# A change to a kernel

A Trainium2 kernel in raw Bass. Each change is traced through the code before it is run; then its result is given, and at the end why.

## The inputs

From the reference program:

~~~python
kernel_name = 'mk_vit_tower_cls_d1_tok_img256_r4_7a7680'
~~~

The reference program's inputs, by name, type and shape:

~~~text
x: float32 [8, 64, 64, 64]
cls_tok: float32 [1, 1, 64]
L0_tok_conv1_w: float32 [16, 64]
L0_tok_conv1_b: float32 [16]
L0_tok_bn_gamma: float32 [16]
L0_tok_bn_beta: float32 [16]
L0_tok_bn_mean: float32 [16]
L0_tok_bn_var: float32 [16]
L0_tok_conv2_w: float32 [9, 16]
L0_tok_conv2_b: float32 [9]
L0_attn_W_Q: float32 [64, 64]
L0_attn_W_K: float32 [64, 64]
L0_attn_W_V: float32 [64, 64]
L0_ffn_attention_mask: float32 [8, 1, 1, 1024]
L0_ffn_wr: float32 [64, 1]
L0_ffn_br: float32 [1]
L0_ffn_w1: float32 [64, 256]
L0_ffn_b1: float32 [256]
L0_ffn_w2: float32 [256, 64]
L0_ffn_b2: float32 [64]
~~~

## The kernel

This version passes the check below. Parts that the changes do not touch are left out, as marked.

~~~python
from contextlib import ExitStack
import concourse.bass as bass
import numpy as np
from concourse import mybir
B, C, H, W = 8, 64, 64, 64
NPAIR = B // 2
CR = C // 4
TAPS = 9
SEQ = C * H + 1
D = W
CH = C * H // 128
HID = 4 * D
GAMMA = 0.96875
SCALE_BASE = 512.0
EPS = 1e-5
TOPK = max(1, int(0.5 * SEQ)) - 1
HS, WS = 5, 16
WB = W // WS
NG = -(-H // HS)
PR, PC = HS + 2, WS + 2
YROW = CR + 1
ROWS_PER_CONV = 512 // W
NCONV = H // ROWS_PER_CONV
NSLOT = CH // 2
NFILL = CH // 4
NQ = CH // 2
NB = HID // 64
LQ, CQ = 4, CH // 4
LR, CP = 8, CH // 8
COLS = CH + 1
VRING, QRING, PRING = 4, 3, 8
CONST = {}
def _layout():
    at = 0
    for name, n in (("ident", 128), ("cmask", 128), ("tri", 128), ("ones", 128), ("ymask", 64),
                    ("tmask", HS * WS), ("sel", 3 * PR * PC), ("blocks", 128),
                    ("rep", 27), ("spread", 128), ("valid", 2 * COLS), ("digits", 6),
                    ("onerow", 1)):
        CONST[name] = (at, at + n)
        at += n
    return at
NCONST = _layout()
def small_constants():
    c = np.zeros((128, NCONST), np.float32)
    def put(name, rows, a):
        s, e = CONST[name]
        c[:rows, s:e] = a.reshape(rows, e - s)
# ... lines 48 to 75 left out
    put("rep", TAPS, np.tile(np.eye(TAPS), 3))
# ... lines 77 to 88 left out
    put("digits", 128, np.tile(np.arange(1.0, 4.0), (128, 2)))
# ... lines 90 to 105 left out
def vit_tower(nc, x, cls_tok, conv1_w, conv1_b, bn_gamma, bn_beta, bn_mean, bn_var, conv2_w, conv2_b,
# ... lines 107 to 109 left out
    ALU, ACT, AX = mybir.AluOpType, mybir.ActivationFunctionType, mybir.AxisListType
    with ExitStack() as ctx:
        def sb(name, shape, dt=fp32):
            return ctx.enter_context(nc.sbuf_tensor(name, shape, dt))
        def sem(name):
            return ctx.enter_context(nc.semaphore(name))
        h_dram = nc.dram_tensor("h_scratch", [B, C * H * W], fp32, kind="Internal").ap()
        cst = sb("cst", [128, NCONST])
        def const(name, rows=128):
            s, e = CONST[name]
            return cst[0:rows, s:e]
# ... lines 121 to 131 left out
        brt = sb("brt", [128, 1])
        bn5 = sb("bn5", [CR, 5])
        c1w = sb("c1w", [CR, C])
        c2t = sb("c2t", [TAPS, YROW])
        c2rep = sb("c2rep", [TAPS, 128])
        c2bd = sb("c2bd", [27, 128])
        bnp = sb("bnp", [128, 5])
        bns = sb("bns", [128, 4])
        w1_conv = sb("w1_conv", [128, 128])
        gen_w = sb("gen_w", [128, 2, 3, PR * PC])
        ones_b = sb("ones_b", [128, 128], bf16)
        tri_b = sb("tri_b", [128, 128], bf16)
        half = sb("half", [128, 2 * CQ])
        xblk = sb("xblk", [128, WB, H + 2, PC])
        scores = sb("scores", [128, 2, 512])
        y_raw = scores
        y3 = sb("y3", [128, H, W])
        patch = sb("patch", [128, 2, WB, 128])
        taps = sb("taps", [128, 2, 2, HS, W])
        strip = sb("strip", [128, 4, HS, W])
        X = sb("X", [128, 2, CH, D])
        xn = sb("xn", [128, CH, 2, D])
        base = sb("base", [128, 2, CH, D])
        yraw = sb("yraw", [128, 2, CH, D])
        xT = sb("xT", [128, CH, 128])
        sq = sb("sq", [128, CH, D])
        st = sb("st", [128, LQ, 5, 2 * CQ])
        def quarter(a, q):
            return a[:, CQ * q:CQ * q + CQ, :, :].rearrange("p c u d -> p u c d") if a is xn \
                else a[:, :, CQ * q:CQ * q + CQ, :]
        def piece(a, r):
            return a[:, :, CP * r:CP * r + CP, :]
        def squares(kind, q):
            if kind:
                return quarter(yraw, q)
            return sq[:, 2 * CQ * (q % 2):2 * CQ * (q % 2) + 2 * CQ, :].rearrange("p (u c) d -> p u c d", u=2)
        def stat(q, n):
            return st[:, q, n, :].rearrange("p (u c) -> p u c", u=2)
        def each_feature(a):
            return a.unsqueeze(3).broadcast_to([128, 2, CQ, D])
# ... lines 172 to 175 left out
        V = sb("V", [128, VRING, 2, 128])
        QKT = sb("QKT", [128, QRING, 2, 2, 128])
        RT = scores[:, :, :].rearrange("p r (u c n) -> p r u c n", u=2, c=2)
        P = sb("P", [128, PRING, 2, D])
# ... lines 180 to 203 left out
        pa = ctx.enter_context(nc.psum_tensor("pa", [128, 2, 512], fp32))
        pv = ctx.enter_context(nc.psum_tensor("pv", [128, 512], fp32))
        pt = ctx.enter_context(nc.psum_tensor("pt", [128, 512], fp32))
        ps = ctx.enter_context(nc.psum_tensor("ps", [128, 4, 512], fp32))
# ... lines 208 to 216 left out
        s_conv, s_yraw = sem("conv1_done"), sem("relu_done")
        s_y3 = sem("y3_ready")
        s_pt, s_patch = sem("patch_transposed"), sem("patch_ready")
        s_gen, s_taps = sem("taps_made"), sem("taps_masked")
        s_app, s_strd = sem("involution_done"), sem("strip_ready")
        s_sum, s_mean, s_cent, s_sq, s_ss, s_var, s_rstd, s_norm = (sem("ln_" + n) for n in (
            "sum", "mean", "centred", "squared", "square_sum", "variance", "rstd", "normed"))
# ... lines 224 to 226 left out
        s_tr, s_qkt, s_u, s_state = sem("qk_transposed"), sem("qkt_ready"), sem("kv_done"), sem("state_ready")
        s_sc, s_ret, s_o, s_h2 = sem("scores_done"), sem("ret_ready"), sem("retention_done"), sem("h2_ready")
        s_prod, s_w = sem("router_products"), sem("router_sums")
        s_cmp, s_cnt, s_chain = sem("count_asked"), sem("count_done"), sem("router_step")
        s_hid, s_gelu, s_y, s_yev = sem("hidden_done"), sem("gelu_done"), sem("ffn_done"), sem("ffn_read")
        s_yb, s_mul, s_fin, s_cls = sem("ffn_biased"), sem("ffn_weighted"), sem("result_ready"), sem("cls_result_ready")
        counting = [s_x, *s_xl, s_out, *s_strip, s_blk, s_conv, s_yraw, s_y3, s_pt, s_patch, s_gen, s_taps, s_app,
                    s_strd, s_sum, s_mean, s_cent, s_sq, s_ss, s_var, s_rstd, s_norm, s_base, s_xt, s_xte, s_qkv,
                    s_rot, s_qk, s_v, s_tr, s_qkt, s_u, s_state, s_sc, s_ret, s_o, s_h2, s_prod, s_w, s_cmp, s_cnt,
                    s_chain, s_hid, s_gelu, s_y, s_yev, s_yb, s_mul, s_fin, s_cls]
        def at(j, per_pair, n):
            reg, add = j
            return reg * per_pair + (1 + max(n + add * per_pair, 0)) if not isinstance(reg, int) \
                else 1 + max((reg + add) * per_pair + n, 0)
        def is_last(j):
            return isinstance(j[0], int) and j[0] == NPAIR - 1
        def counts(j, n):
            bank = pa[:, 0, :] if n < NEARLY and not isinstance(j[0], int) else pt
            return bank[:, 6 * (n % 2):6 * (n % 2) + 6].rearrange("p (u k) -> p u k", k=3)
        def pair(j):
            return j[0] + j[1]
        def rows(g):
            return min(HS, H - HS * g)
        N_SETUP_LOADS = 16 * 17
        N_CONV_LOADS = 16 * 9
        NDIG = 8
        NREQ = 2 * NDIG + 2
        SUM_STRIPS = (1, 2, 4, 6)
        FIRST_ASKING = NG - 6
        TWICE, LATE = 9, 4
        LATE_FILLS = {1: 4, 2: 5, 5: 6, 6: 7}
        NEARLY = 6
        NCHAIN = 103
        NORMS = 2 * LQ
        NSTORED = 16 * (2 * LQ + 2)
        block = ctx.enter_context(nc.Block())
        def walk(eng, first, retention, involution, ffn):
            first()
            with eng.Fori(0, NPAIR - 1) as i:
                retention((i, 0))
                involution((i, 1))
                ffn((i, 0), True)
            retention((NPAIR - 1, 0))
            ffn((NPAIR - 1, 0), False)
# ... lines 271 to 273 left out
            def load(dst, src):
                loads[0] += 1
                sp.dma_start(dst, src).then_inc(s_load, 16)
            def load_image(j, buffers=(sq, sq)):
                sp.wait_ge(s_ss, at((j[0], j[1] - 1), NORMS, LQ))
                for n, dst in enumerate(buffers):
                    if dst is sq:
                        sp.wait_ge(s_blk, at(j, 2, n))
                    src = x[bass.ds(pair(j) * 2, 2), :, H // 2 * n:H // 2 * (n + 1), :]
                    signal = s_x_first if n == 0 and isinstance(j[0], int) else s_x
                    sp.dma_start(dst[:, :, :], src.rearrange("b c h w -> (b c) h w")).then_inc(signal, 16)
                    if signal is s_x_first:
                        for i, a in enumerate((conv1_b, bn_mean, bn_gamma, bn_beta)):
                            sp.dma_start(bn5[:, i:i + 1], a.rearrange("(p a) -> p a", a=1)).then_inc(s_cload, 16)
            def store_strips(j):
                for g in range(NG):
                    nh = rows(g)
                    sp.wait_ge(s_strd, at(j, NG, g + 1))
                    dst = h_dram[bass.ds(pair(j) * 2, 2), :].rearrange("b (c n) -> (b c) n", c=C)
                    sp.dma_start(dst[:, g * HS * W:(g * HS + nh) * W],
                                 strip[:, g % 4, 0:nh, :].rearrange("p h w -> p (h w)")).then_inc(s_strip[g % 4], 16)
            def load_tokens(j):
                for n in range(4):
                    per = 16 * len(range(n, NG, 4))
                    sp.wait_ge(s_strip[n], at(j, per, per))
                sp.wait_ge(s_base, at(j, LQ, 0))
                for q in range(LQ):
                    cs = slice(CQ * q, CQ * q + CQ)
                    for u in range(2):
                        src = h_dram[bass.ds(pair(j) * 2 + u, 1), :].rearrange("a (c l d) -> l (a c) d", l=128, d=D)
                        sp.dma_start(X[:, u, cs, :], src[:, cs, :]).then_inc(s_xl[q], 16)
            def store_result(j):
                for q in range(LQ):
                    sp.wait_ge(s_fin, at(j, LR, LR // LQ * (q + 1)))
                    cs = slice(CQ * q, CQ * q + CQ)
                    for u in range(2):
                        dst = out[bass.ds(pair(j) * 2 + u, 1), 1:SEQ, :].rearrange("a (c l) d -> l (a c) d", l=128)
                        sp.dma_start(dst[:, cs, :], yraw[:, u, cs, :]).then_inc(s_out, 16)
# ... lines 312 to 329 left out
            def first():
                store_strips((0, 0))
                load_tokens((0, 0))
            def ffn(j, more):
                if more:
                    load_tokens((j[0], j[1] + 1))
                store_result(j)
            def retention(j):
                if not isinstance(j[0], int):
                    load_image((j[0], j[1] + 1))
# ... lines 340 to 342 left out
        def _(pool):
            def centre(j, kind, q):
                m = LQ * kind + q
                pool.wait_ge(s_mean, at(j, NORMS, m + 1))
                pool.wait_ge(s_xt, at(j, 2 * NFILL, NFILL * (kind - 1) + NFILL // LQ * (q + 1)))
                if kind == 0:
                    pool.wait_ge(s_w, at(j, LQ, 0))
                nc.gpsimd.tensor_tensor(quarter(xn, q), quarter(X, q), each_feature(stat(q, 1)),
                                        ALU.subtract).then_inc(s_cent, 1)
            def root(j, kind, q):
                pool.wait_ge(s_var, at(j, NORMS, LQ * kind + q + 1))
                nc.gpsimd.tensor_tensor(st[:, q, 4, :], st[:, q, 3, :], half[:, 0:2 * CQ], ALU.pow).then_inc(s_rstd, 1)
            def normalise(j, kind, q):
                pool.wait_ge(s_rstd, at(j, NORMS, LQ * kind + q + 1))
                nc.gpsimd.tensor_tensor(quarter(xn, q), quarter(xn, q), each_feature(stat(q, 4)),
                                        ALU.mult).then_inc(s_norm, 1)
            def router_product(j, q):
                pool.wait_ge(s_norm, at(j, NORMS, LQ + q + 1))
                pool.wait_ge(s_ss, at(j, NORMS, LQ + q + 1))
                nc.gpsimd.tensor_tensor(quarter(yraw, q), quarter(xn, q),
                                        wr_b[:, :].unsqueeze(1).unsqueeze(1).broadcast_to([128, 2, CQ, D]),
                                        ALU.mult).then_inc(s_prod, 1)
            def base_quarter(j, q):
                pool.wait_ge(s_norm, at(j, NORMS, LQ + q + 1))
                pool.wait_ge(s_fin, at(j, LR, 0))
                nc.gpsimd.tensor_tensor(quarter(base, q), quarter(X, q), quarter(xn, q), ALU.add).then_inc(s_base, 1)
            def add_terms(j, t):
                pool.wait_ge(s_rot, at(j, NSLOT, t + 1))
                pool.wait_ge(s_u, at(j, NSLOT, t - 1))
                o, a, b = (v.rearrange("p (f e n) -> p f e n", e=2, n=32)
                           for v in (qk[:, t % 2, :], t1[:, t % 2, :], t2[:, t % 2, :]))
                nc.gpsimd.tensor_tensor(o[:, :, 0, :], a[:, :, 0, :], b[:, :, 0, :], ALU.subtract)
                nc.gpsimd.tensor_tensor(o[:, :, 1, :], a[:, :, 1, :], b[:, :, 1, :], ALU.add).then_inc(s_qk, 1)
            def bias(j, r):
                pool.wait_ge(s_yev, at(j, NQ, NQ // LR * (r + 1)))
                nc.gpsimd.tensor_tensor(piece(yraw, r), piece(yraw, r),
                                        b2t[:, :].unsqueeze(1).unsqueeze(1).broadcast_to([128, 2, CP, D]),
                                        ALU.add).then_inc(s_yb, 1)
# ... lines 381 to 393 left out
            def first():
                for n in (16, 30):
                    pool.wait_ge(s_setup, n)
                    nc.gpsimd.tensor_tensor(cst1[:, 3:4], cst1[:, 2:3], half[0:1, 0:1], ALU.pow).then_inc(s_setup, 1)
                centre((0, 0), 0, 0)
                centre((0, 0), 0, 1)
                for q in range(LQ):
                    root((0, 0), 0, q)
                add_terms((0, 0), 0)
            def retention(j):
# ... lines 404 to 412 left out
                normalise(j, 1, 1)
                if is_last(j):
                    root(j, 1, 2)
                    normalise(j, 1, 2)
# ... lines 417 to 421 left out
            def involution(j):
                jn = (j[0], j[1] - 1)
                router_product(jn, 0)
                root(jn, 1, 2)
                router_product(jn, 1)
                normalise(jn, 1, 2)
                router_product(jn, 2)
                for q in range(LQ - 1):
                    base_quarter(jn, q)
                root(jn, 1, 3)
                normalise(jn, 1, 3)
                router_product(jn, 3)
                base_quarter(jn, 3)
# ... lines 435 to 450 left out
        def _(act):
            def cut_image(j, n, b):
                if b == 0:
                    act.wait_ge(s_app, at(j, NG, 0))
                    if n == 0 and isinstance(j[0], int):
                        act.wait_ge(s_x_first, 16)
                    else:
                        act.wait_ge(s_x, at(j, 32, 16 * (n + 1)))
                r0 = 1 + H // 2 * n
                first_col, last_col = max(WS * b - 1, 0), min(WS * b + WS + 1, W)
                d0 = first_col - (WS * b - 1)
                src = yraw[:, 0, :, :] if n == 1 and isinstance(j[0], int) else sq
                last = nc.scalar.activation(xblk[:, b, r0:r0 + H // 2, d0:d0 + last_col - first_col],
                                            src[:, :, first_col:last_col], ACT.Copy)
                if b == WB - 1:
                    last.then_inc(s_blk, 1)
            def relus(j, ns=range(NCONV)):
                for n in ns:
                    act.wait_ge(s_conv, at(j, NCONV, n + 1))
                    act.wait_ge(s_y3, at(j, NCONV, n - 1))
                    if n < 2 and not isinstance(j[0], int):
                        act.wait_ge(s_o, at((j[0], j[1] - 1), NSLOT, NSLOT - 1 + n))
                    nc.scalar.activation(y_raw[:, n % 2, :], pa[:, n % 2, :], ACT.Relu,
                                         bias=bns[:, 3:4], scale=bns[:, 2:3]).then_inc(s_yraw, 1)
            def involution(j, norm2=True):
                if norm2:
                    relus(j)
                for g in range(NG + 1):
                    if norm2 and g == 2:
                        square((j[0], j[1] - 1), 1, 3)
                    if g < NG:
                        K = (rows(g) + 2) * PC
                        act.wait_ge(s_pt, at(j, NG, g + 1))
                        act.wait_ge(s_app, at(j, NG, g - 1))
                        nc.scalar.activation(patch[0:K, g % 2, :, :].rearrange("p b c -> p (b c)"),
                                             p_patch[g % 2][0:K, :], ACT.Copy).then_inc(s_patch, 1)
                        if norm2 and g >= NG - NFILL:
                            read_fill((j[0], j[1] - 1), 1, g - NG + NFILL, pa[:, 1, :])
                    if g >= 1:
                        q = g - 1
                        nh = rows(q)
                        act.wait_ge(s_app, at(j, NG, q + 1))
                        act.wait_ge(s_strip[q % 4], at(j, 16 * len(range(q % 4, NG, 4)), 16 * (q // 4)))
                        nc.scalar.activation(strip[:, q % 4, 0:nh, :].rearrange("p h w -> p (h w)"),
                                             ps[:, 2 + q % 2, 0:nh * W], ACT.Copy).then_inc(s_strd, 1)
            def square(j, kind, q):
                m = LQ * kind + q
                act.wait_ge(s_cent, at(j, NORMS, m + 1))
                if kind:
                    act.wait_ge(s_out, at(j, NSTORED, 0))
                else:
                    act.wait_ge(s_blk, at(j, 2, 2))
                    act.wait_ge(s_ss, at(j, NORMS, m - 1))
                nc.scalar.activation(squares(kind, q), quarter(xn, q), ACT.Square).then_inc(s_sq, 1)
            def read_v(j, t):
                act.wait_ge(s_qkv, at(j, NSLOT, t + 1))
                act.wait_ge(s_o, at(j, NSLOT, t - VRING + 1))
                nc.scalar.activation(V[:, t % VRING, :, :].rearrange("p c d -> p (c d)"),
                                     pv[:, 0:256], ACT.Copy).then_inc(s_v, 1)
            def read_fill(j, kind, n, bank):
                act.wait_ge(s_xt, at(j, 2 * NFILL, NFILL * kind + n + 1))
                if kind:
                    act.wait_ge(s_qkv, at(j, NSLOT, NSLOT))
                else:
                    act.wait_ge(s_hid, at((j[0], j[1] - 1), NB * NQ, NB * (2 * n + 2)))
                nc.scalar.activation(xT[:, 4 * n:4 * n + 4, :].rearrange("p c l -> p (c l)"),
                                     bank, ACT.Copy).then_inc(s_xte, 1)
            def retention(j):
                for k in range(NSLOT + 1):
                    for n, first_slot in enumerate((5, 11)):
                        if not isinstance(j[0], int) and 0 <= k - first_slot < WB:
                            cut_image((j[0], j[1] + 1), n, k - first_slot)
                    if 1 <= k < NSLOT:
                        read_v(j, k)
                    if k >= 1:
                        t = k - 1
                        act.wait_ge(s_tr, at(j, NSLOT, t + 1))
                        act.wait_ge(s_o, at(j, NSLOT, t - QRING + 1))
                        nc.scalar.activation(QKT[:, t % QRING, :, :, :].rearrange("p c a l -> p (c a l)"),
                                             pt[:, :], ACT.Copy).then_inc(s_qkt, 1)
                    if k >= 8 and k % 4 == 0:
                        square(j, 1, k // 4 - 2)
                if is_last(j):
                    square(j, 1, 3)
            def ffn(j, more):
                if not more:
                    for n in range(NFILL // 2):
                        read_fill(j, 1, n, pa[:, n % 2, :])
                for k in range(NQ + 1):
# ... lines 540 to 548 left out
                    if more and k >= NQ - NFILL and k < NQ:
                        read_fill((j[0], j[1] + 1), 0, k - NQ + NFILL, pv[:, :])
                    if not more and k in LATE_FILLS:
                        read_fill(j, 1, LATE_FILLS[k], pv[:, :])
                    if k >= 1:
# ... lines 554 to 592 left out
        def _(dve):
            def ln_sum(j, kind, q):
                m = LQ * kind + q
                if kind == 0:
                    dve.wait_ge(s_xl[q], at(j, 32, 32))
                else:
                    dve.wait_ge(s_h2, at(j, NSLOT, NSLOT // LQ * (q + 1)))
                dve.wait_ge(s_norm, at(j, NORMS, m + 1 - LQ))
                nc.vector.tensor_reduce(stat(q, 0), quarter(X, q), AX.X, ALU.add).then_inc(s_sum, 1)
                dve.wait_ge(s_sum, at(j, NORMS, m + 1))
                nc.vector.tensor_scalar(st[:, q, 1, :], st[:, q, 0, :], 1.0 / D, None, ALU.mult).then_inc(s_mean, 1)
            def ln_var(j, kind, q):
                m = LQ * kind + q
                dve.wait_ge(s_sq, at(j, NORMS, m + 1))
                nc.vector.tensor_reduce(stat(q, 2), squares(kind, q), AX.X, ALU.add).then_inc(s_ss, 1)
                dve.wait_ge(s_ss, at(j, NORMS, m + 1))
                nc.vector.tensor_scalar(st[:, q, 3, :], st[:, q, 2, :], 1.0 / D, EPS, ALU.mult, ALU.add).then_inc(s_var, 1)
            def centre(j, kind, q):
                m = LQ * kind + q
                dve.wait_ge(s_mean, at(j, NORMS, m + 1))
                dve.wait_ge(s_cent, at(j, NORMS, m))
                dve.wait_ge(s_xt, at(j, 2 * NFILL, NFILL * (kind - 1) + NFILL // LQ * (q + 1)))
                if kind == 0:
                    dve.wait_ge(s_base, at(j, LQ, 0))
                nc.vector.tensor_tensor(quarter(xn, q), quarter(X, q), each_feature(stat(q, 1)),
                                        ALU.subtract).then_inc(s_cent, 1)
            def normalise(j, kind, q):
                m = LQ * kind + q
                dve.wait_ge(s_rstd, at(j, NORMS, m + 1))
                dve.wait_ge(s_norm, at(j, NORMS, m))
                nc.vector.tensor_tensor(quarter(xn, q), quarter(xn, q), each_feature(stat(q, 4)),
                                        ALU.mult).then_inc(s_norm, 1)
            def y3_mask(j, n):
                dve.wait_ge(s_yraw, at(j, NCONV, n + 1))
                r0 = n * ROWS_PER_CONV
                nc.vector.tensor_tensor(
                    y3[:, r0:r0 + ROWS_PER_CONV, :],
                    y_raw[:, n % 2, :].rearrange("p (h w) -> p h w", w=W),
                    const("ymask").unsqueeze(1).broadcast_to([128, ROWS_PER_CONV, W]),
                    ALU.mult).then_inc(s_y3, 1)
            def mask_taps(j, g, u):
                nh = rows(g)
                K = (nh + 2) * PC
                dve.wait_ge(s_gen, at(j, 2 * NG, 2 * g + u + 1))
                dve.wait_ge(s_app, at(j, NG, g - 1))
                shape = [K, nh, WB, WS]
                nc.vector.tensor_tensor(
                    taps[0:K, g % 2, u, 0:nh, :].rearrange("p h (b w) -> p h b w", w=WS),
                    ps[0:K, u, 0:nh * W].rearrange("p (h b w) -> p h b w", b=WB, w=WS),
                    const("tmask", K).rearrange("p (h w) -> p h w", w=WS)[:, 0:nh, :].unsqueeze(2).broadcast_to(shape),
                    ALU.mult).then_inc(s_taps, 1)
            def involution(j):
                for n in range(NCONV):
                    y3_mask(j, n)
                for g in range(NG):
                    for u in range(2):
                        mask_taps(j, g, u)
            def after(n):
                dve.wait_ge(s_setup, n)
            zeroed = (w1_conv[:, :], wqk_bd[:, :, :, :, :], wv_bd[:, :, :], wt[:, :, :],
# ... lines 653 to 685 left out
            def block_diagonals():
                for u in range(2):
                    hs = slice(64 * u, 64 * u + 64)
                    for a in range(2):
                        nc.vector.tensor_copy(wqk_bd[hs, a, u, :, :],
                                              wqkv[hs, a, :].rearrange("p (j e) -> p e j", e=2))
                    last = nc.vector.tensor_copy(wv_bd[hs, u, :], wqkv[hs, 2, :])
                last.then_inc(s_zero, 1)
# ... lines 694 to 733 left out
            def first_state(j):
                dve.wait_ge(s_o, at(j, NSLOT, 0))
                for u in range(2):
                    r = slice(64 * u, 64 * u + 64)
                    last = nc.vector.tensor_copy(P[r, PRING - 1, u, :], P0[r, :])
                last.then_inc(s_state, 1)
# ... lines 740 to 745 left out
                def halves(a, e):
                    return a.rearrange("p (f u e n) -> p f u e n", f=4, u=2, e=2)[:, :, :, e, :]
                def table(a, n):
                    return a[:, ch, :].rearrange("p c (f n) -> p (c f) n", f=2).unsqueeze(2).broadcast_to([128, 4, n, 32])
# ... lines 750 to 777 left out
            def states(j, t):
                dve.wait_ge(s_u, at(j, NSLOT, t + 1))
                dve.wait_ge(s_o, at(j, NSLOT, t - 3))
                for c in range(2):
                    ch = 2 * t + c
                    dve.wait_ge(s_state, at(j, CH + 1, ch + 1))
                    for u in range(2):
                        r = slice(64 * u, 64 * u + 64)
                        last = nc.vector.scalar_tensor_tensor(P[r, ch % PRING, u, :], P[r, (ch - 1) % PRING, u, :],
                                                              GAMMA ** 128.0, ps[r, 3, 64 * c:64 * c + 64],
                                                              ALU.mult, ALU.add)
                    last.then_inc(s_state, 1)
            def mask_scores(j, t):
                dve.wait_ge(s_sc, at(j, NSLOT, t + 1))
                dve.wait_ge(s_o, at(j, NSLOT, t - 1))
                nc.vector.tensor_tensor(RT[:, t % 2, :, :, :],
                                        ps[:, 0:2, 0:256].rearrange("p u (c n) -> p u c n", c=2),
                                        const("cmask").unsqueeze(1).unsqueeze(1).broadcast_to([128, 2, 2, 128]),
                                        ALU.mult).then_inc(s_ret, 1)
            def add_residual(j, t):
                dve.wait_ge(s_o, at(j, NSLOT, t + 1))
                xs = X[:, :, 2 * t:2 * t + 2, :]
                nc.vector.tensor_tensor(xs, ps[:, 2, 0:256].rearrange("p (c u d) -> p u c d", u=2, c=2), xs,
                                        ALU.add).then_inc(s_h2, 1)
            def retention(j):
                for k in range(NSLOT + 3):
                    if 2 <= k < NSLOT:
                        rotate(j, k)
                    if 0 <= k - 1 < NSLOT:
                        states(j, k - 1)
                    if 0 <= k - 2 < NSLOT:
                        mask_scores(j, k - 2)
                    if 0 <= k - 3 < NSLOT:
                        add_residual(j, k - 3)
                    if k >= 6 and k % 4 == 2 and (k < NSLOT or is_last(j)):
                        ln_sum(j, 1, k // 4 - 1)
                    if k >= 9 and k % 4 == 1:
                        ln_var(j, 1, k // 4 - 2)
                if is_last(j):
                    centre(j, 1, 3)
                    ln_var(j, 1, 3)
                    normalise(j, 1, 3)
                    for q in range(LQ):
                        router_sum(j, q)
            def router_sum(j, q):
                dve.wait_ge(s_prod, at(j, LQ, q + 1))
                nc.vector.tensor_reduce(wt[:, :, 1 + CQ * q:1 + CQ * q + CQ], quarter(yraw, q),
                                        AX.X, ALU.add).then_inc(s_w, 1)
            chained = [0]
            def link(j, ins):
                chained[0] += 1
                ins.then_inc(s_chain, 1)
                dve.wait_ge(s_chain, at(j, NCHAIN, chained[0]))
            def router_keys(j):
                chained[0] = 0
                dve.wait_ge(s_w, at(j, LQ, LQ))
                link(j, nc.vector.tensor_scalar(wt[:, :, 1:COLS], wt[:, :, 1:COLS], brt[:, 0:1], None, ALU.add))
                bits = wt[:, :, :].bitcast(i32)
                k0, k1 = key[:, 0, :, :], key[:, 1, :, :]
                link(j, nc.vector.tensor_scalar(k0, bits, 31, -2 ** 31, ALU.arith_shift_right, ALU.bitwise_or))
                link(j, nc.vector.tensor_tensor(k1, k0, bits, ALU.bitwise_xor))
                link(j, nc.vector.tensor_scalar(k0.bitcast(u32), k1.bitcast(u32), 16, None, ALU.logical_shift_right))
                link(j, nc.vector.tensor_scalar(k1, k1, 65535, None, ALU.bitwise_and))
                valid = const("valid").rearrange("p (u c) -> p u c", u=2)
                link(j, nc.vector.scalar_tensor_tensor(hi[:, :, :], k0, 1.0, valid, ALU.add, ALU.mult))
            def bc():
                return cand[:, :].unsqueeze(2).broadcast_to([128, 2, COLS])
            def low_halves(j):
                link(j, nc.vector.tensor_tensor(cmp[:, :, :], hi[:, :, :], bc(), ALU.is_equal))
                link(j, nc.vector.tensor_tensor(cmp2[:, :, :], hi[:, :, :], bc(), ALU.is_gt))
                link(j, nc.vector.scalar_tensor_tensor(lo[:, :, :], key[:, 1, :, :], 1.0, cmp[:, :, :], ALU.add, ALU.mult))
                link(j, nc.vector.scalar_tensor_tensor(lo[:, :, :], cmp2[:, :, :], 70000.0, lo[:, :, :], ALU.mult, ALU.add))
            def next_thresholds(j, n):
                link(j, nc.vector.scalar_tensor_tensor(
                    thr[:, :, :], const("digits").rearrange("p (u k) -> p u k", k=3), float(4 ** (NDIG - 1 - n % NDIG)),
                    cand[:, :].unsqueeze(2).broadcast_to([128, 2, 3]), ALU.mult, ALU.add))
            def ask_digit(j, vals):
                shape = [128, 2, 3, COLS]
                link(j, nc.vector.tensor_tensor(cmp3, vals[:, :, :].unsqueeze(2).broadcast_to(shape),
                                                thr[:, :, :].unsqueeze(3).broadcast_to(shape), ALU.is_ge))
                with nc.allow_low_precision("counts up to COLS are exact in bfloat16"):
                    nc.vector.tensor_reduce(part[:, :, :], cmp3, AX.X, ALU.add).then_inc(s_cmp, 1)
            def take_digit(j, n):
                dve.wait_ge(s_cnt, at(j, NREQ, n + 1))
                link(j, nc.vector.tensor_scalar(dlt[:, :, :], counts(j, n), float(TOPK), None, ALU.is_ge))
                link(j, nc.vector.tensor_reduce(digit[:, :], dlt[:, :, :], AX.X, ALU.add))
                link(j, nc.vector.scalar_tensor_tensor(cand[:, :], digit[:, :], float(4 ** (NDIG - 1 - n % NDIG)),
                                                       cand[:, :], ALU.mult, ALU.add))
            def router_step(j, n):
# ... lines 867 to 872 left out
                if n < 2 * NDIG:
                    next_thresholds(j, n)
                    ask_digit(j, hi if n < NDIG else lo)
                elif n == 2 * NDIG:
                    link(j, nc.vector.tensor_tensor(cmp[:, :, :], lo[:, :, :], bc(), ALU.is_gt))
                    with nc.allow_low_precision("counts up to COLS are exact in bfloat16"):
                        nc.vector.tensor_reduce(part[:, :, 0:1].rearrange("p u k -> p (u k)"), cmp[:, :, :],
                                                AX.X, ALU.add).then_inc(s_cmp, 1)
                else:
                    dve.wait_ge(s_cnt, at(j, NREQ, n))
                    above = counts(j, n - 1)[:, :, 0:1].rearrange("p u k -> p (u k)")
# ... lines 884 to 892 left out
                link(j, nc.vector.tensor_tensor(flat, flat, totals, ALU.subtract))
                link(j, nc.vector.tensor_tensor(flat, flat, inside, ALU.add))
                link(j, nc.vector.tensor_tensor(rank[:, :, :], rank[:, :, :],
                                                need[:, :].unsqueeze(2).broadcast_to([128, 2, COLS]), ALU.is_lt))
                link(j, nc.vector.tensor_tensor(rank[:, :, :], rank[:, :, :], tie[:, :, :], ALU.mult))
                link(j, nc.vector.tensor_tensor(rank[:, :, :], rank[:, :, :], cmp[:, :, :], ALU.add))
                dve.wait_ge(s_out, at(j, NSTORED, 0))
                link(j, nc.vector.tensor_tensor(wsel[:, :, :], rank[:, :, :], wt[:, :, :], ALU.mult))
                cz = czz.rearrange("p (u d) -> p u d", u=2)
                link(j, nc.vector.tensor_tensor(cz, cy.unsqueeze(1).broadcast_to([1, 2, D]),
                                                wsel[0:1, :, 0:1].broadcast_to([1, 2, D]), ALU.mult))
                nc.vector.tensor_tensor(cz, cz, cbase.unsqueeze(1).broadcast_to([1, 2, D]), ALU.add).then_inc(s_cls, 1)
                assert chained[0] == NCHAIN, chained[0]
            def involution_and_router(j):
                jn = (j[0], j[1] - 1)
                for n in range(NCONV):
                    y3_mask(j, n)
                    if n == 1:
                        ln_sum(jn, 1, 3)
                for g in range(NG):
                    for u in range(2):
                        mask_taps(j, g, u)
                    if g == 0:
                        centre(jn, 1, 3)
                    if g == 3:
                        ln_var(jn, 1, 3)
                    if g in SUM_STRIPS:
                        router_sum(jn, SUM_STRIPS.index(g))
                    if g == FIRST_ASKING:
                        router_keys(jn)
                    if g >= FIRST_ASKING:
                        router_step(jn, g - FIRST_ASKING)
                router_step(jn, NEARLY)
            def ffn(j, more):
                nx = (j[0], j[1] + 1)
                sums = {NEARLY + 3 + q: q for q in range(LQ)}
                variances = {NEARLY + 5 + q: q for q in range(LQ)}
                if not more:
                    router_keys(j)
                for n in range(NEARLY + 1 if more else 0, NREQ):
                    router_step(j, n)
                    if more and n in sums:
# ... lines 935 to 955 left out
        def _(pe):
            mm = nc.tensor.matmul
            def conv(j, n):
                pe.wait_ge(s_yraw, at(j, NCONV, n - 1))
                pe.wait_ge(s_rot, at(j, NSLOT, min(n, 1) - 1))
                pe.wait_ge(s_blk, at(j, 2, 1 + 2 * n // NCONV))
                r0 = 1 + n * ROWS_PER_CONV
                mm(pa[:, n % 2, :].rearrange("p (h b w) -> p b h w", b=WB, w=WS), w1_conv[:, :],
                   xblk[:, :, r0:r0 + ROWS_PER_CONV, 1:WS + 1], start=True, stop=True).then_inc(s_conv, 1)
            def count(j, n):
                pe.wait_ge(s_cmp, at(j, NREQ, n + 1))
                if n < NREQ - 1:
                    mm(counts(j, n), ones_b[:, :], part[:, :, :], start=True, stop=True).then_inc(s_cnt, 1)
                else:
                    ties = tie[:, :, :].rearrange("p u c -> p (u c)")
                    mm(pt[:, 64:64 + 2 * COLS], tri_b[:, :], ties, start=True, stop=True)
                    mm(pt[:, 192:192 + 2 * COLS], ones_b[:, :], ties, start=True, stop=True).then_inc(s_cnt, 1)
            def fill(j, kind, n, bank, ahead=0):
                pe.wait_ge(s_norm, at(j, NORMS, LQ * kind + n // (NFILL // LQ) + 1))
                pe.wait_ge(s_xte, at(j, 2 * NFILL, NFILL * kind + n - min(n, ahead)))
                for c in range(4):
                    last = nc.tensor.transpose(bank[:, 128 * c:128 * c + 128],
                                               xn[:, 4 * n + c, :, :].rearrange("p u d -> p (u d)"), const("ident"))
                last.then_inc(s_xt, 1)
            def involution(j):
                looped = not isinstance(j[0], int)
                jn = (j[0], j[1] - 1)
                for n in range(2 if looped else 0, NCONV):
                    conv(j, n)
                pe.wait_ge(s_gen_w, 1)
                pe.wait_ge(s_yraw, at(j, NCONV, NCONV))
                pe.wait_ge(s_h2, at(j, NSLOT, 0))
                pe.wait_ge(s_qkt, at(j, NSLOT, 0))
                pe.wait_ge(s_v, at(j, NSLOT, 0))
                pe.wait_ge(s_state, at(j, CH + 1, 0))
                for k in range(NG + 1):
                    if k < NG:
                        g, nh = k, rows(k)
                        K = (nh + 2) * PC
                        pe.wait_ge(s_patch, at(j, NG, g - 1))
                        for b in range(WB):
                            last = nc.tensor.transpose(p_patch[g % 2][0:K, 128 * b:128 * b + 128],
                                                       xblk[:, b, HS * g:HS * g + nh + 2, :].rearrange("p r s -> p (r s)"),
                                                       const("ident"))
                        last.then_inc(s_pt, 1)
                        pe.wait_ge(s_y3, at(j, NCONV, (HS * g + nh - 1) // ROWS_PER_CONV + 1))
                        for u in range(2):
                            pe.wait_ge(s_taps, at(j, 2 * NG, 2 * (g - 1) + u + 1))
                            dst = ps[0:K, u, 0:nh * W].rearrange("p (h w) -> p h w", w=W)
                            for rh in range(3):
                                last = mm(dst[:, rh:nh:3, :], gen_w[:, u, rh, 0:K],
                                          y3[:, HS * g + rh:HS * g + nh:3, :], start=True, stop=True)
                            last.then_inc(s_gen, 1)
                        if looped and k > FIRST_ASKING:
                            count(jn, k - 1 - FIRST_ASKING)
                        if looped and k >= NG - NFILL:
                            fill(jn, 1, k - NG + NFILL, pa[:, 1, :])
                    if k >= 1:
                        g, nh = k - 1, rows(k - 1)
                        K = (nh + 2) * PC
                        pe.wait_ge(s_patch, at(j, NG, g + 1))
                        pe.wait_ge(s_taps, at(j, 2 * NG, 2 * g + 2))
                        pe.wait_ge(s_strd, at(j, NG, g - 1))
                        for b in range(WB):
                            for u in range(2):
                                dst = ps[64 * u:64 * u + 64, 2 + g % 2, 0:nh * W].rearrange("p (h w) -> p h w", w=W)
                                last = mm(dst[:, :, WS * b:WS * b + WS], patch[0:K, g % 2, b, 64 * u:64 * u + 64],
                                          taps[0:K, g % 2, u, 0:nh, WS * b:WS * b + WS], start=True, stop=True)
                        last.then_inc(s_app, 1)
            def project(j, t, fills=NFILL):
                pe.wait_ge(s_yev, at((j[0], j[1] - 1), NQ, NQ - 1 + min(t, 1)))
                pe.wait_ge(s_xte, at(j, 2 * NFILL, fills))
                pe.wait_ge(s_rot, at(j, NSLOT, t - 1))
                pe.wait_ge(s_v, at(j, NSLOT, t))
                for c in range(2):
                    lhsT = xT[:, 2 * t + c, :]
                    mm(pa[:, t % 2, 256 * c:256 * c + 256], lhsT,
                       wqk_bd[:, :, :, :, :].rearrange("p a u e j -> p (a u e j)"), start=True, stop=True)
                    last = mm(pv[:, 128 * c:128 * c + 128], lhsT,
                              wv_bd[:, :, :].rearrange("p u d -> p (u d)"), start=True, stop=True)
                last.then_inc(s_qkv, 1)
            def retention(j):
                pe.wait_ge(s_gelu, at(j, NB * NQ, 0))
                pe.wait_ge(s_cls, at(j, 1, 0))
                pe.wait_ge(s_strd, at(j, NG, NG))
                pe.wait_ge(s_taps, at(j, 2 * NG, 2 * NG))
                pe.wait_ge(s_patch, at(j, NG, NG))
                pe.wait_ge(s_yraw, at(j, NCONV, NCONV))
                pe.wait_ge(s_xte, at(j, 2 * NFILL, NFILL))
                for k in range(NSLOT + 3):
                    if 2 <= k < NSLOT:
                        project(j, k)
                    if not is_last(j) and NSLOT <= k < NSLOT + 2:
                        conv((j[0], j[1] + 1), k - NSLOT)
                    if 0 <= k - 1 < NSLOT:
                        t = k - 1
                        pe.wait_ge(s_qk, at(j, NSLOT, t + 1))
                        pe.wait_ge(s_qkt, at(j, NSLOT, t))
                        src = qk[:, t % 2, :].rearrange("p (c a n) -> p c a n", c=2, a=2)
                        for c in range(2):
                            for a in range(2):
                                last = nc.tensor.transpose(pt[:, 128 * (2 * c + a):128 * (2 * c + a) + 128],
                                                           src[:, c, a, :], const("ident"))
                        last.then_inc(s_tr, 1)
                        pe.wait_ge(s_v, at(j, NSLOT, t + 1))
                        pe.wait_ge(s_state, at(j, CH + 1, 2 * t + 1))
                        for c in range(2):
                            for u in range(2):
                                last = mm(ps[64 * u:64 * u + 64, 3, 64 * c:64 * c + 64],
                                          src[:, c, 1, 64 * u:64 * u + 64],
                                          V[:, t % VRING, c, 64 * u:64 * u + 64], start=True, stop=True)
                        last.then_inc(s_u, 1)
                    if 0 <= k - 2 < NSLOT:
                        t = k - 2
                        pe.wait_ge(s_qkt, at(j, NSLOT, t + 1))
                        pe.wait_ge(s_ret, at(j, NSLOT, t))
                        for c in range(2):
                            for u in range(2):
                                r = slice(64 * u, 64 * u + 64)
                                last = mm(ps[:, u, 128 * c:128 * c + 128], QKT[r, t % QRING, c, 1, :],
                                          QKT[r, t % QRING, c, 0, :], start=True, stop=True)
                        last.then_inc(s_sc, 1)
                    if 0 <= k - 3 < NSLOT:
                        t = k - 3
                        pe.wait_ge(s_ret, at(j, NSLOT, t + 1))
                        pe.wait_ge(s_state, at(j, CH + 1, 2 * t + 2))
                        pe.wait_ge(s_h2, at(j, NSLOT, t))
                        for c in range(2):
                            mm(ps[:, 2, 128 * c:128 * c + 128], QKT[:, t % QRING, c, 0, :],
                               P[:, (2 * t + c - 1) % PRING, :, :].rearrange("p u d -> p (u d)"),
                               start=True, stop=False)
                            for u in range(2):
                                last = mm(ps[:, 2, 128 * c + 64 * u:128 * c + 64 * u + 64], RT[:, t % 2, u, c, :],
                                          V[:, t % VRING, c, 64 * u:64 * u + 64], start=False, stop=(u == 1))
                        last.then_inc(s_o, 1)
            def ffn(j, more):
                pe.wait_ge(s_h2, at(j, NSLOT, NSLOT))
                pe.wait_ge(s_state, at(j, CH + 1, CH + 1))
                pe.wait_ge(s_qkt, at(j, NSLOT, NSLOT))
                if more:
                    nx = (j[0], j[1] + 1)
                    pe.wait_ge(s_taps, at(nx, 2 * NG, 2 * NG))
                    pe.wait_ge(s_yraw, at(nx, NCONV, NCONV))
                    pe.wait_ge(s_patch, at(nx, NG, NG))
                if not more:
                    for n in range(NFILL // 2):
                        fill(j, 1, n, pa[:, n % 2, :], ahead=1)
                asked = NEARLY - 1 if more else 0
                for k in range(NQ + 1):
                    if k < NQ:
# ... lines 1106 to 1117 left out
                    if more and k >= NQ - NFILL and k < NQ:
                        fill(nx, 0, k - NQ + NFILL, pv[:, :])
                    if not more and k in LATE_FILLS:
                        fill(j, 1, LATE_FILLS[k], pv[:, :])
                    if more and k == NQ:
                        project(nx, 0)
                    if k == 1 and more:
                        pe.wait_ge(s_cmp, at(j, NREQ, NEARLY + 1))
                    if k == 1 and not more:
                        pe.wait_ge(s_xte, at(j, 2 * NFILL, NFILL + NFILL // 2))
                    if k >= 1:
# ... lines 1129 to 1131 left out
                        for c in range(2):
                            if c and k >= (TWICE if more else LATE) and asked < NREQ:
                                count(j, asked)
                                asked += 1
# ... lines 1136 to 1158 left out
            def class_token():
                pe.wait_ge(s_yraw, at((0, 0), NCONV, NCONV))
                pe.wait_ge(s_load, N_SETUP_LOADS)
                pe.wait_ge(s_setup, 18)
# ... lines 1163 to 1185 left out
            def first():
                involution((0, 0))
                class_token()
                pe.wait_ge(s_strd, at((0, 0), NG, NG))
                for n in range(NFILL):
                    if n >= NFILL - 2:
                        project((0, 0), n - (NFILL - 2), fills=1)
                    fill((0, 0), 0, n, ps[:, n % 4, :], ahead=3)
            walk(pe, first, retention, involution, ffn)
_INS = ['x', 'cls_tok', 'L0_tok_conv1_w', 'L0_tok_conv1_b', 'L0_tok_bn_gamma', 'L0_tok_bn_beta', 'L0_tok_bn_mean',
        'L0_tok_bn_var', 'L0_tok_conv2_w', 'L0_tok_conv2_b', 'L0_attn_W_Q', 'L0_attn_W_K', 'L0_attn_W_V',
        'L0_ffn_wr', 'L0_ffn_br', 'L0_ffn_w1', 'L0_ffn_b1', 'L0_ffn_w2', 'L0_ffn_b2']
def kernel(**inputs):
# ... lines 1199 to 1206 left out
    for name, a in feeds:
        arrays[f"in_{name}_dram"] = a
        args.append(nc.dram_tensor(f"in_{name}_dram", a.shape, _mybir.dt.from_np(a.dtype), kind="ExternalInput").ap())
    args.append(nc.dram_tensor("out_0_dram", (B, SEQ, D), _mybir.dt.float32, kind="ExternalOutput").ap())
# ... lines 1211 to 1214 left out
~~~

## The check

Each version is built for the chip and then run in the instruction-level simulator with its race detector on. The run must end, and the outputs must be finite and agree with the reference within bounds. A version can fail by a data race, a semaphore race, a deadlock, NaN or inf, wrong values, a read of memory that it has not written, or a refusal by the build. The simulator fills memory that was never written with NaN and refuses most reads of bytes that still belong to an earlier tile. The race detector takes semaphore waits and drains, with what follows from them, as order. Queue order serves between TensorE's matmuls and transposes, except in the row-tile case below; on another engine it does not order a compute instruction's write after an earlier compute instruction's read, whatever the distance. It also counts as data races, when nothing orders them, two engines on one PSUM bank and 32-partition quadrant, reads included; two matmuls from different row tiles of one tiling mode into one bank and quadrant; and two Pool instructions in which different Q7 cores both read or both write the same 16 partitions, the cores being counted from each operand's start partition. A wait on an engine's compute instruction covers its earlier compute instructions. Most reads of SBUF or PSUM bytes last written under another tensor's name are refused, padding included.

## Change 1, to the kernel above

~~~diff
--- before.py
+++ after.py
@@ -144,10 +144,10 @@
         half = sb("half", [128, 2 * CQ])
         xblk = sb("xblk", [128, WB, H + 2, PC])
         scores = sb("scores", [128, 2, 512])
-        y_raw = scores
         y3 = sb("y3", [128, H, W])
         patch = sb("patch", [128, 2, WB, 128])
         taps = sb("taps", [128, 2, 2, HS, W])
+        y_raw = taps[:, :, :, :, :].rearrange("p r u h w -> p (r u h w)")[:, 0:1024].rearrange("p (r n) -> p r n", r=2)
         strip = sb("strip", [128, 4, HS, W])
         X = sb("X", [128, 2, CH, D])
         xn = sb("xn", [128, CH, 2, D])
@@ -468,8 +468,8 @@
                 for n in ns:
                     act.wait_ge(s_conv, at(j, NCONV, n + 1))
                     act.wait_ge(s_y3, at(j, NCONV, n - 1))
-                    if n < 2 and not isinstance(j[0], int):
-                        act.wait_ge(s_o, at((j[0], j[1] - 1), NSLOT, NSLOT - 1 + n))
+                    if n == 0:
+                        act.wait_ge(s_app, at(j, NG, 0))
                     nc.scalar.activation(y_raw[:, n % 2, :], pa[:, n % 2, :], ACT.Relu,
                                          bias=bns[:, 3:4], scale=bns[:, 2:3]).then_inc(s_yraw, 1)
             def involution(j, norm2=True):
@@ -809,6 +809,8 @@
                         mask_scores(j, k - 2)
                     if 0 <= k - 3 < NSLOT:
                         add_residual(j, k - 3)
+                    if not is_last(j) and k >= NSLOT:
+                        y3_mask((j[0], j[1] + 1), k - NSLOT)
                     if k >= 6 and k % 4 == 2 and (k < NSLOT or is_last(j)):
                         ln_sum(j, 1, k // 4 - 1)
                     if k >= 9 and k % 4 == 1:
@@ -905,9 +907,9 @@
                 assert chained[0] == NCHAIN, chained[0]
             def involution_and_router(j):
                 jn = (j[0], j[1] - 1)
-                for n in range(NCONV):
+                for n in range(3, NCONV):
                     y3_mask(j, n)
-                    if n == 1:
+                    if n == 5:
                         ln_sum(jn, 1, 3)
                 for g in range(NG):
                     for u in range(2):
@@ -980,7 +982,7 @@
             def involution(j):
                 looped = not isinstance(j[0], int)
                 jn = (j[0], j[1] - 1)
-                for n in range(2 if looped else 0, NCONV):
+                for n in range(5 if looped else 0, NCONV):
                     conv(j, n)
                 pe.wait_ge(s_gen_w, 1)
                 pe.wait_ge(s_yraw, at(j, NCONV, NCONV))
@@ -1045,8 +1047,8 @@
                 for k in range(NSLOT + 3):
                     if 2 <= k < NSLOT:
                         project(j, k)
-                    if not is_last(j) and NSLOT <= k < NSLOT + 2:
-                        conv((j[0], j[1] + 1), k - NSLOT)
+                    if not is_last(j) and k >= NSLOT:
+                        conv((j[0], j[1] + 1), 2 * (k - NSLOT))
                     if 0 <= k - 1 < NSLOT:
                         t = k - 1
                         pe.wait_ge(s_qk, at(j, NSLOT, t + 1))
@@ -1075,6 +1077,8 @@
                                 last = mm(ps[:, u, 128 * c:128 * c + 128], QKT[r, t % QRING, c, 1, :],
                                           QKT[r, t % QRING, c, 0, :], start=True, stop=True)
                         last.then_inc(s_sc, 1)
+                    if not is_last(j) and NSLOT <= k < NSLOT + 2:
+                        conv((j[0], j[1] + 1), 2 * (k - NSLOT) + 1)
                     if 0 <= k - 3 < NSLOT:
                         t = k - 3
                         pe.wait_ge(s_ret, at(j, NSLOT, t + 1))
~~~

### Trace

1. The hunks, in order.
- H1: `y_raw` leaves `scores` and becomes a view of the first 1024 elements per partition of `taps`, shape [128, 2, 512].
- H2: `relus` drops the `s_o` waits for n < 2 and waits on `s_app >= at(j, NG, 0)` at n == 0.
- H3: DVE `retention` issues `y3_mask(next, k - NSLOT)` at k = 16, 17, 18.
- H4: DVE `involution_and_router` runs `y3_mask` for n = 3..7; `ln_sum(jn, 1, 3)` follows n == 5.
- H5: PE looped `involution` starts `conv` at n = 5.
- H6, H7: PE `retention` issues `conv` 0, 2, 4 at the top of k = 16, 17, 18, and `conv` 1, 3 after the scores of k = 16, 17, into `pa[:, n % 2]`.

2. Constants. CH = 32, NSLOT = 16, NCONV = 8, NG = 13, NQ = 16, NORMS = 8. `at(j, per, n)` = 1 + per·pair + n. Counts: PE issues conv 0, 1, 2, 3, 4 in retention and 5, 6, 7 in involution, eight in order. DVE issues masks 0, 1, 2, then 3..7, also eight in order. The per-pair semaphore totals are unchanged.

3. Layout of the view. `taps` holds 2·2·5·64 = 1280 fp32 per partition; slot g % 2 = 0 is elements 0..639, slot 1 is 640..1279. `y_raw[:, 0]` is 0..511 and `y_raw[:, 1]` is 512..1023, inside the row. It is one tensor under one name, and `relus` writes all 128 partitions of a half before `y3_mask` reads it (`s_yraw >= n + 1`). `RT` alone now uses `scores`, so the dropped `s_o` waits no longer guard an SBUF alias.

4. Does relu 0 overwrite taps still being read? PE reads `taps` in the matmuls ending in `then_inc(s_app, 1)`. For pair p, `at(j, NG, 0)` = 1 + 13p requires all 13 groups of pair p − 1. Those matmuls waited on `s_taps >= 2g + 2`, so the DVE writes of `mask_taps` are covered too. For pair 0 the value is 1, the base value. Relus 1..7 follow on ACT after the same wait. Closed by `act.wait_ge(s_app, at(j, NG, 0))`.

5. Does `mask_taps` overwrite `y_raw` before it is read? `mask_taps(j, 0, 0)` writes elements 0..319 on K = 126 partitions. It waits `s_gen >= 1`, and PE reaches gen only after `pe.wait_ge(s_yraw, at(j, NCONV, NCONV))`, so all ACT writes are done. The DVE reads need order too, since queue order on DVE does not order a write after an earlier read. Relu 7 waits `s_y3 >= at(.., 6)`, which covers masks 0..5. Mask 6 reads elements 0..511 and mask 7 reads 512..1023. Gen for g = 0 waits only `s_y3 >= (0 + 5 − 1)//8 + 1 = 1`. `mask_taps` has `s_app >= g − 1`, clamped to the base. So the semaphores of `mask_taps(j, 0, 0)` do not cover mask 6.

6. Is there another wait on DVE between mask 6 and that write? In the loop: `ln_sum(jn, 1, 3)` holds `dve.wait_ge(s_sum, ...)` on its own reduce, but it sits after n == 5, so it covers masks up to 5. Mask 7 waits `s_yraw >= 8`, which again reaches only mask 5. Then `mask_taps(j, 0, 0)` follows directly. In the first pair, the printed DVE `involution(j)` has the same sequence with nothing between: masks 0..7, then `mask_taps(j, 0, 0)`. Does PE bring the order? After its convs, its waits before gen 0 are `s_gen_w`, `s_yraw`, `s_h2`, `s_qkt`, `s_v`, `s_state` at n = 0, `s_patch`, `s_y3 >= 1` and `s_taps` clamped. None is incremented by a DVE instruction after mask 6 in this pair, except possibly `s_gen_w`, a single setup increment whose place is left out. If setup placed it after the masks of pair 0, it would cover pair 0 only. In pair 1 the value 1 is long met. The write of elements 0..319 in `mask_taps(j, 0, 0)` is therefore unordered against the read of 0..511 in `y3_mask(j, 6)`; u = 1 (320..639) also overlaps mask 7's 512..1023. This is a write after read on DVE with no wait, a data race by the stated rule.

7. Could a deadlock come earlier? In the loop ACT runs `relus(j)` at the start of its involution, after its retention, which ends at k = 16 with the QKT copy for t = 15 (`s_tr >= 16`, `s_o >= 13`) and `square(j, 1, 2)`. That square needs `s_cent >= 7` from Pool's centre of quarter 2, which needs `ln_sum(j, 1, 2)` at DVE k = 14, before the new masks. PE at k = 16: conv 0, transposes t = 15, scores t = 14, conv 1, output t = 13. `s_o >= 13` comes from PE k = 15. PE k = 17 top: conv 2 waits relu 0. ACT is free for relu 0 after PE k = 16 transposes. DVE k = 16: `states` 15, `mask_scores` 14, `add_residual` 13, mask 0 (needs relu 0). PE k = 17: scores 15 need `s_ret >= 15` (DVE k = 16, before mask 0), conv 3 needs relu 1 (only conv 1), output 14 needs `s_h2 >= 14`, met. DVE k = 17: mask 1, then `ln_var(j, 1, 2)`. PE k = 18: conv 4 needs relu 2, which needs conv 2 and mask 0; output 15 needs `s_ret >= 16` and `s_h2 >= 15`, both before mask 1. DVE k = 18: mask 2 needs relu 2. The chain resolves on the printed lines; Pool's `retention` is partly left out.

8. `s_blk` for conv 4: 1 + 8//8 = 2, the second cut, done at ACT k = 14. PSUM `pa`: conv n waits `s_yraw >= n − 1`, the read of the same bank by relu n − 2; conv 0 and 1 keep their `s_rot` waits for `rotate` 14 and 15, at(next, 16, −1) and at(next, 16, 0). Conv 1 now sits at k = 16, with `s_rot` reaching 16 at DVE k = 15. Closed by those waits.

9. `y3` written earlier: mask 0 of pair p + 1 follows relu 0, which waits `s_app` for all of pair p, and those matmuls follow the gen matmuls that read `y3` on PE. Ordered through that chain. The moved `ln_sum(jn, 1, 3)` only delays `s_mean`, which DVE's own `centre` takes at g == 0.

10. Weighing. Counts, PSUM banks and the wait chain close. The fault found is that of step 6: `mask_taps(j, 0, 0)` writes `taps` bytes that `y3_mask(j, 6)` reads through `y_raw`, on one engine, without a covering wait. It holds on every schedule, most likely in pair 0 and otherwise in the first loop trip. The forecast is a data race.

Verdict before the run: it fails with a data race (chance of passing: 7 in 100).

### Result

The version failed with a data race.

~~~text
RaceCondition: Single-core race (core 0)
WRITE(taps) without proper synchronization with prior op READ(taps) which is DVE instruction #29, but this WRITE is only synchronized with DVE instructions through #28.
Prior Instruction I-2202 : DVE TensorTensor wait:S[relu_done]>=8 out=[dt.float32@y3_set+3072:[[4096, 128], [1, 512]]] in=[dt.float32@taps_set:[[1280, 128], [1, 512]], dt.float32@cst_set+512:[[1390, 128], [0, 8], [1, 64]]] op=AluOpType.mult  update:S[y3_ready]++1
Current Instruction I-2207 : DVE TensorTensor wait:S[involution_done]>=1 out=[dt.float32@taps_set:[[1280, 126], [1, 320]]] in=[dt.float32@ps_set:[[2048, 126], [1, 320]], dt.float32@cst_set+576:[[1390, 126], [16, 5], [0, 4], [1, 16]]] op=AluOpType.mult  update:S[taps_masked]++1
~~~

## Trying a fix

Step 6 found this. I-2202, DVE #29 with `relu_done` >= 8, is pair 0's `y3_mask(j, 6)` reading `taps` 0..511; I-2207 is `mask_taps(j, 0, 0)` writing 0..319 on 126 partitions. Order reaches only #28. H1's alias set it off; strip 0 needs all eight masks' completion.

~~~diff
--- before.py
+++ after.py
@@ -634,4 +634,6 @@
                 nh = rows(g)
                 K = (nh + 2) * PC
+                if g == 0:
+                    dve.wait_ge(s_y3, at(j, NCONV, NCONV))
                 dve.wait_ge(s_gen, at(j, 2 * NG, 2 * g + u + 1))
                 dve.wait_ge(s_app, at(j, NG, g - 1))
~~~

Both DVE walks call `mask_taps`, so one wait covers pair 0 and every loop pair, masks 6 and 7, and later strips through DVE's earlier wait. All eight masks are already issued by then, and they need no `mask_taps`, so no deadlock follows. No count changes. The remaining risk is a second fault in the moved convolutions or in a left-out use of `taps`; the printed waits for both close, which favours a pass. Chance of passing: 87 in 100.

The patched version passed the check.

The run confirms that the added `s_y3` wait closes the reported race and that no second fault was hidden behind it; the patched version was not run on a chip. The patch cures the fault. It also orders mask 7 before the first `mask_taps` write, whose elements 0..319 need only mask 6; mask 7 matters from u = 1. The moved convolutions stay, and no printed place needs the same mending.

## Why change 1 failed

The rule comes from the check: DVE queue order does not order a write after an earlier read. Before the change, `y_raw = scores` kept the bytes that `y3_mask` reads apart from those that `mask_taps` writes, so neither function needed a wait on the other.

Harm on a chip is unsettled (not run): the Trainium skill's page "VectorE: DVE Perf Modes" measures stale same-engine reads after writes, which is the other order.

The trace in hindsight. Steps 5 and 6 decided it. Two phrases hold only for pair 0. Step 5's "clamped to the base": for pair p ≥ 1 in the loop, the `s_app` wait at g = 0 is 13p, one below the base 1 + 13p. Step 6's "`s_taps` clamped": there it is 26p for u = 0. Neither affects the finding. Step 6's "None is incremented by a DVE instruction after mask 6" is too wide: mask 7 raises `s_y3` and `mask_taps` raises `s_taps`. What holds is that no value PE waits for before gen 0 needs mask 6 or a later DVE instruction.

Step 6's doubt about the left-out `s_gen_w` increment is settled: it does not cover mask 6 in pair 0. Step 7 rested on Pool's left-out `retention`; the patched version's pass shows no deadlock in the simulator.

To carry over. When a buffer becomes a view of another tensor, check the owner's writes against the view's last reads, and the view's writes against the owner's last reads, same-engine pairs included. A ring wait that lags by two slots, like `s_y3` at n − 1, leaves the last two reads uncovered.
